# Start-up order of the input and bias loads, and the order of the GpSimd steps in the final pair loop

A Trainium2 kernel in raw Bass, reviewed for correctness before it was run.

## The reference

~~~python
import numpy as np
import jax
import jax.numpy as jnp
def _softmax(x, axis=-1):
    return jax.nn.softmax(x, axis=axis)
def _gelu(x):
    return jax.nn.gelu(x, approximate=True)
def _silu(x):
    return jax.nn.silu(x)
def _sigmoid(x):
    return jax.nn.sigmoid(x)
def _layernorm(x, axis=-1, eps=1e-05):
    m = jnp.mean(x, axis=axis, keepdims=True)
    v = jnp.var(x, axis=axis, keepdims=True)
    return (x - m) / jnp.sqrt(v + eps)
def _scatter_add(tgt, idx, src, axis=0):
    return tgt.at[idx].add(src)
def _segment_sum(src, seg, n):
    return jax.ops.segment_sum(src, seg, n)
kernel_name = 'mk_gnn_preln_d2_gnn_r32_379704'
def setup_inputs(seed: int=0):
    np.random.seed(seed)
    _w = jnp.asarray
    def _rec_inputs():
        import jax
        import jax.numpy as jnp
        _gk = jax.random.key(seed)
        x = -0.0006008 + 1.001 * jax.random.normal(jax.random.fold_in(_gk, 1), (3125, 256), jnp.float32)
        _s = jax.random.randint(jax.random.fold_in(_gk, 2), (25000,), 0, 3125, jnp.int32)
        _d = jax.random.randint(jax.random.fold_in(_gk, 3), (25000,), 0, 3125, jnp.int32)
        _loop = jnp.arange(3125, dtype=jnp.int32)
        src = jnp.concatenate([_s, _d, _loop])
        dst = jnp.concatenate([_d, _s, _loop])
        _o = jnp.argsort(dst, stable=True)
        src = src[_o]
        dst = dst[_o]
        edge_type_2 = jax.random.randint(jax.random.fold_in(_gk, 12), (53125,), 0, 2, jnp.int32)
        edge_weight = jax.random.uniform(jax.random.fold_in(_gk, 13), (53125,), jnp.float32, 0.0, 1)
        return (x, src, dst, edge_type_2, edge_weight)
    x, src, dst, edge_type_2, edge_weight = _rec_inputs()
    def _L0_gnn_setup():
        import jax, jax.numpy as jnp
        import numpy as np
        N_NODES = 10000
        N_EDGES = 10000
        D = 256
        D_OUT = 256
        NUM_REL = 2
        key = jax.random.key(seed)
        ks = jax.random.split(key, 16)
        s = 1.0 / np.sqrt(D)
        inp = {}
        inp['feat'] = jax.random.normal(ks[0], (N_NODES, D), dtype=jnp.float32)
        inp['src'] = jax.random.randint(ks[1], (N_EDGES,), 0, N_NODES, dtype=jnp.int32)
        inp['dst'] = jax.random.randint(ks[2], (N_EDGES,), 0, N_NODES, dtype=jnp.int32)
        inp['rel'] = jax.random.randint(ks[3], (N_EDGES,), 0, NUM_REL, dtype=jnp.int32)
        inp['W_rel'] = jax.random.normal(ks[4], (NUM_REL, D, D), dtype=jnp.float32) * s
        inp['b_rel'] = jax.random.normal(ks[5], (NUM_REL, D), dtype=jnp.float32) * s
        inp['W_ih'] = jax.random.normal(ks[6], (4 * D, D), dtype=jnp.float32) * s
        inp['b_ih'] = jax.random.normal(ks[7], (4 * D,), dtype=jnp.float32) * s
        inp['b_hh'] = jax.random.normal(ks[8], (4 * D,), dtype=jnp.float32) * s
        h = D // 2
        inp['W1'] = jax.random.normal(ks[9], (h, D), dtype=jnp.float32) * s
        inp['b1'] = jax.random.normal(ks[10], (h,), dtype=jnp.float32) * s
        inp['W2'] = jax.random.normal(ks[11], (h, h), dtype=jnp.float32) * (1.0 / np.sqrt(h))
        inp['b2'] = jax.random.normal(ks[12], (h,), dtype=jnp.float32) * (1.0 / np.sqrt(h))
        inp['W3'] = jax.random.normal(ks[13], (D_OUT, h), dtype=jnp.float32) * (1.0 / np.sqrt(h))
        inp['b3'] = jax.random.normal(ks[14], (D_OUT,), dtype=jnp.float32) * (1.0 / np.sqrt(h))
        return inp
    _L0_gnn_all = _L0_gnn_setup()
    _L0_gnn_in = {k: v for k, v in _L0_gnn_all.items() if k in ('W_rel', 'b_rel', 'W_ih', 'b_ih', 'b_hh', 'W1', 'b1', 'W2', 'b2', 'W3', 'b3')}
    del _L0_gnn_all
    def _L1_gnn_setup():
        import jax, jax.numpy as jnp
        import numpy as np
        N_NODES = 3125
        N_EDGES = 100000
        DIM_IN = 256
        DIM_OUT = 256
        key = jax.random.key(seed)
        ks = jax.random.split(key, 8)
        feat_in = jax.random.normal(ks[0], (N_NODES, DIM_IN), dtype=jnp.float32)
        edge_row = jax.random.randint(ks[1], (N_EDGES,), 0, N_NODES, dtype=jnp.int32)
        edge_col = jax.random.randint(ks[2], (N_EDGES,), 0, N_NODES, dtype=jnp.int32)
        edge_val = jax.random.uniform(ks[3], (N_EDGES,), dtype=jnp.float32)
        s1 = 1.0 / np.sqrt(DIM_IN)
        s2 = 1.0 / np.sqrt(DIM_OUT)
        W1 = jax.random.normal(ks[4], (DIM_IN, DIM_OUT), dtype=jnp.float32) * s1
        b1 = jnp.zeros((DIM_OUT,), dtype=jnp.float32)
        W2 = jax.random.normal(ks[5], (DIM_OUT, DIM_OUT), dtype=jnp.float32) * s2
        b2 = jnp.zeros((DIM_OUT,), dtype=jnp.float32)
        eps = jnp.zeros((1,), dtype=jnp.float32)
        offset = jnp.zeros((DIM_OUT,), dtype=jnp.float32)
        scale = jnp.ones((DIM_OUT,), dtype=jnp.float32)
        return {'feat_in': feat_in, 'edge_row': edge_row, 'edge_col': edge_col, 'edge_val': edge_val, 'W1': W1, 'b1': b1, 'W2': W2, 'b2': b2, 'eps': eps, 'offset': offset, 'scale': scale}
    _L1_gnn_all = _L1_gnn_setup()
    _L1_gnn_in = {k: v for k, v in _L1_gnn_all.items() if k in ('W1', 'b1', 'W2', 'b2', 'eps', 'offset', 'scale')}
    del _L1_gnn_all
    return {'x': x, 'src': src, 'dst': dst, 'edge_type_2': edge_type_2, 'edge_weight': edge_weight, 'L0_gnn_W_rel': _L0_gnn_in['W_rel'], 'L0_gnn_b_rel': _L0_gnn_in['b_rel'], 'L0_gnn_W_ih': _L0_gnn_in['W_ih'], 'L0_gnn_b_ih': _L0_gnn_in['b_ih'], 'L0_gnn_b_hh': _L0_gnn_in['b_hh'], 'L0_gnn_W1': _L0_gnn_in['W1'], 'L0_gnn_b1': _L0_gnn_in['b1'], 'L0_gnn_W2': _L0_gnn_in['W2'], 'L0_gnn_b2': _L0_gnn_in['b2'], 'L0_gnn_W3': _L0_gnn_in['W3'], 'L0_gnn_b3': _L0_gnn_in['b3'], 'L1_gnn_W1': _L1_gnn_in['W1'], 'L1_gnn_b1': _L1_gnn_in['b1'], 'L1_gnn_W2': _L1_gnn_in['W2'], 'L1_gnn_b2': _L1_gnn_in['b2'], 'L1_gnn_eps': _L1_gnn_in['eps'], 'L1_gnn_offset': _L1_gnn_in['offset'], 'L1_gnn_scale': _L1_gnn_in['scale']}
def reference(x, src, dst, edge_type_2, edge_weight, L0_gnn_W_rel, L0_gnn_b_rel, L0_gnn_W_ih, L0_gnn_b_ih, L0_gnn_b_hh, L0_gnn_W1, L0_gnn_b1, L0_gnn_W2, L0_gnn_b2, L0_gnn_W3, L0_gnn_b3, L1_gnn_W1, L1_gnn_b1, L1_gnn_W2, L1_gnn_b2, L1_gnn_eps, L1_gnn_offset, L1_gnn_scale):
    import jax
    import jax.numpy as jnp
    def _L0_gnn_ref(feat, src, dst, rel, W_rel, b_rel, W_ih, b_ih, b_hh, W1, b1, W2, b2, W3, b3):
        import jax, jax.numpy as jnp
        import numpy as np
        N_NODES = 10000
        N_EDGES = 10000
        D = 256
        D_OUT = 256
        NUM_REL = 2
        n_nodes = feat.shape[0]
        S = feat[src]
        def edge_nn(x, W, b):
            h = jax.nn.relu(x @ W.T + b)
            return jax.nn.relu(h @ W.T + b)
        msgs = jnp.zeros_like(S)
        for r in range(W_rel.shape[0]):
            msgs = jnp.where((rel == r)[:, None], edge_nn(S, W_rel[r], b_rel[r]), msgs)
        agg = jax.ops.segment_sum(msgs, dst, num_segments=n_nodes)
        gates = agg @ W_ih.T + b_ih + b_hh
        i, f, g, o = jnp.split(gates, 4, axis=-1)
        c = jax.nn.sigmoid(i) * jnp.tanh(g)
        hn = jax.nn.sigmoid(o) * jnp.tanh(c)
        x = jax.nn.relu(hn @ W1.T + b1)
        x = jax.nn.relu(x @ W2.T + b2)
        return x @ W3.T + b3
    def _L1_gnn_ref(feat_in, edge_row, edge_col, edge_val, W1, b1, W2, b2, eps, offset, scale):
        import jax, jax.numpy as jnp
        import numpy as np
        N_NODES = 3125
        N_EDGES = 100000
        DIM_IN = 256
        DIM_OUT = 256
        msg = edge_val[:, None] * feat_in[edge_col]
        aggr = jax.ops.segment_sum(msg, edge_row, num_segments=feat_in.shape[0])
        aggr = aggr + (1.0 + eps) * feat_in
        h = jnp.maximum(aggr @ W1 + b1, 0.0) @ W2 + b2
        h = jnp.maximum(h, 0.0)
        mean = jnp.mean(h, axis=1, keepdims=True)
        var = jnp.var(h, axis=1, keepdims=True) + 1e-10
        return (h - mean) * scale * jax.lax.rsqrt(var) + offset
    h = jnp.maximum(_layernorm(x, axis=-1), 0.0)
    x = x + _L0_gnn_ref(h, src, dst, edge_type_2, L0_gnn_W_rel, L0_gnn_b_rel, L0_gnn_W_ih, L0_gnn_b_ih, L0_gnn_b_hh, L0_gnn_W1, L0_gnn_b1, L0_gnn_W2, L0_gnn_b2, L0_gnn_W3, L0_gnn_b3)
    h = jnp.maximum(_layernorm(x, axis=-1), 0.0)
    x = x + _L1_gnn_ref(h, src, dst, edge_weight, L1_gnn_W1, L1_gnn_b1, L1_gnn_W2, L1_gnn_b2, L1_gnn_eps, L1_gnn_offset, L1_gnn_scale)
    return x
_drawn_inputs = setup_inputs
def setup_inputs(seed=0):
    import zlib
    import numpy as np
    out = dict(_drawn_inputs(seed))
    spreads = {'L1_gnn_b1': (0.0, 0.382),
     'L1_gnn_b2': (0.0, 0.1),
     'L1_gnn_offset': (0.0, 0.1),
     'L1_gnn_scale': (1.0, 0.2)}
    factors = {'L0_gnn_b_ih': 8.0, 'L0_gnn_b_hh': 8.0}
    for name, (base, spread) in spreads.items():
        noise = np.random.default_rng([zlib.crc32(name.encode()), seed]).standard_normal(out[name].shape)
        drawn = base * np.exp(spread * noise) if base else spread * noise
        out[name] = jnp.asarray(drawn.astype(out[name].dtype))
    for name, factor in factors.items():
        out[name] = (out[name] * factor).astype(out[name].dtype)
    return out
~~~

## The kernel before

This version passed the check below.

Parts that the change does not touch are left out, as marked.

~~~python
from contextlib import ExitStack
import concourse.bass as bass
from concourse import mybir
P = 128
F32 = mybir.dt.float32
I32 = mybir.dt.int32
ALU = mybir.AluOpType
ACT = mybir.ActivationFunctionType
AX = mybir.AxisListType
GROUP = 8
ACCS = 4
LAG = 3
def gnn_kernel(nc, x, src, dst, edge_type_2, edge_weight, W_rel, b_rel, W_ih, b_ih, b_hh, W1, b1, W2, b2,
               W3, b3, G_W1, G_b1, G_W2, G_b2, G_eps, G_offset, G_scale, out):
    NODES, D = x.shape
    EDGES = src.shape[0]
    NT = -(-NODES // P)
    LAST = NODES - (NT - 1) * P
    ET = -(-EDGES // P)
    NG = ET // GROUP
    NPAIR = NG // 2
    ROWS = NT * P + P
    KD = D // P
    assert D == 256 and NG * GROUP == ET and NG % 2 == 0 and ET <= 512 and NPAIR == NT + 1
    assert ROWS == 26 * P and b1.shape[0] == P
    EC = -(-ET // P)
    FULL = (EC - 1) * P
    RT = ET - FULL
    PART = EDGES - (ET - 1) * P
    ZROW = 2 * NODES
    FLAG = NG
    ctx = ExitStack()
    with ctx:
        def sb(name, shape, dt=F32):
            return ctx.enter_context(nc.sbuf_tensor(name, shape, dt))
        def sem(name):
            return ctx.enter_context(nc.semaphore(name))
        msg_table = nc.dram_tensor("msg_table", [2 * NODES + 1, D], F32).ap()
        g_table = nc.dram_tensor("g_table", [ROWS, D], F32).ap()
        acc = [nc.dram_tensor(f"acc{k}", [ROWS, D], F32).ap() for k in range(ACCS)]
# ... lines 41 to 50 left out
        zeros = sb("zeros", [P, D])
        rel_raw = sb("rel_raw", [P, 2, KD, D])
        relT = sb("relT", [P, 2, KD, D])
        ih_raw = sb("ih_raw", [P, 6, D])
# ... lines 55 to 63 left out
        NB = 22
# ... lines 65 to 67 left out
        gate_half = sb("gate_half", [P, 8])
        brel_b = sb("brel_b", [P, 2, D])
        b3_row = sb("b3_row", [1, D])
        b2_row = sb("b2_row", [1, D])
# ... lines 72 to 74 left out
        eps_b = sb("eps_b", [P, 1])
        xr = sb("xr", [P, NT, D])
        aggT = sb("aggT", [P, KD, ROWS])
        e_int = sb("e_int", [P, 3, EC, P], I32)
# ... lines 79 to 113 left out
        oh = sb("oh", [P, 2, GROUP, P])
        tg = sb("tg", [P, 6, P])
        cell = sb("cell", [P, 2, P])
        tcell = sb("tcell", [P, 2, P])
        hn = sb("hn", [P, 2, P])
        x1T = sb("x1T", [P, P])
        x2T = sb("x2T", [P, P])
        grow = sb("grow", [P, D])
        gsc = sb("gsc", [P, D])
        onep = sb("onep", [P, 1])
        wloc = sb("wloc", [P, GROUP])
        scol = sb("scol", [P, 2, GROUP])
        same = sb("same", [P, 2, GROUP, P])
        ohw = oh
        prior = sb("prior", [P, GROUP, P])
        dup = sb("dup", [P, GROUP])
        sidx_f = sb("sidx_f", [P, GROUP])
        sidx = sb("sidx", [P, ET], I32)
        sx = sb("sx", [P, 2, GROUP], I32)
        m_sb = sb("m_sb", [P, 2, GROUP, P])
        hwin = sb("hwin", [P, 2, D])
        comb = sb("comb", [P, 2, GROUP, D])
        fa = [msgs[:, q].rearrange("p (k u) d -> p k u d", k=ACCS) for q in range(2)]
        def pair_of(buffer, slot):
            return buffer.rearrange("p a b -> p (a b)")[:, slot * 2 * D:(slot + 1) * 2 * D].rearrange("p (u d) -> p u d", u=2)
        f_s01 = pair_of(comb[:, 0], 0)
        f_s23 = [pair_of(comb[:, 0], 1 + q) for q in range(2)]
        f_tot = [pair_of(comb[:, 1], q) for q in range(2)]
        f_rT = [pair_of(comb[:, 1], 2 + q) for q in range(2)]
        f_r = [pair_of(oh[:, 0], q) for q in range(2)]
        f_n = pair_of(oh[:, 1], 0)
        f_q = [pair_of(same[:, 0], q) for q in range(2)]
        f_o = [pair_of(same[:, 1], q) for q in range(2)]
        bank = [ctx.enter_context(nc.psum_tensor(f"bank{i}", [P, 512], F32)) for i in range(8)]
        s_xin = [sem(f"s_xin{i}") for i in range(3)]
        s_edges = sem("s_edges"); s_wrel = sem("s_wrel"); s_bias = sem("s_bias"); s_wts = sem("s_wts")
        s_pad = sem("s_pad"); s_zero = sem("s_zero"); s_zrow = sem("s_zrow"); s_aggz = sem("s_aggz")
        s_const = sem("s_const"); s_const_step = sem("s_const_step")
        s_relps = sem("s_relps"); s_relT = sem("s_relT")
        s_ef = sem("s_ef"); s_eps_ps = sem("s_eps_ps"); s_eT = sem("s_eT")
        s_base_ps = sem("s_base_ps"); s_base = sem("s_base"); s_prep = sem("s_prep")
        s_viol = sem("s_viol"); s_ctrl = sem("s_ctrl"); s_gidx = sem("s_gidx")
        s_wps = sem("s_wps"); s_wT = sem("s_wT"); s_gb = sem("s_gb")
        s_stats0 = sem("s_stats0"); s_aggr0 = sem("s_aggr0"); s_veps0 = sem("s_veps0"); s_rstd0 = sem("s_rstd0")
        s_mv_of = sem("s_mv_of"); s_mrs0 = sem("s_mrs0"); s_nbias0 = sem("s_nbias0")
        s_stats = sem("s_stats"); s_aggr = sem("s_aggr"); s_veps = sem("s_veps"); s_rstd = sem("s_rstd"); s_nbias = sem("s_nbias")
        s_hrow = sem("s_hrow"); s_tr = sem("s_tr"); s_hT = sem("s_hT"); s_a = sem("s_a"); s_mid = sem("s_mid")
        s_b = sem("s_b"); s_ysum = sem("s_ysum"); s_yrow = sem("s_yrow")
        s_ystored = [sem(f"s_ystored{r}") for r in range(2)]
        s_staged = [sem(f"s_staged{b}") for b in range(2)]
        s_gathered = [sem(f"s_gathered{b}") for b in range(2)]
        s_oh = sem("s_oh"); s_summed = sem("s_summed"); s_added = sem("s_added")
        s_gates = sem("s_gates"); s_tg = sem("s_tg"); s_cell = sem("s_cell"); s_tcell = sem("s_tcell")
        s_hn = sem("s_hn"); s_w1 = sem("s_w1"); s_x1 = sem("s_x1"); s_w2 = sem("s_w2"); s_x2 = sem("s_x2")
        s_w3 = sem("s_w3"); s_xr = sem("s_xr"); s_hrow1 = sem("s_hrow1")
        s_tr1 = sem("s_tr1"); s_hT1 = sem("s_hT1"); s_g = sem("s_g"); s_grow = sem("s_grow"); s_gsc = sem("s_gsc")
        s_off = sem("s_off")
        s_gstored = sem("s_gstored"); s_acc0 = sem("s_acc0")
        g_staged = sem("g_staged"); g_gathered = sem("g_gathered"); g_loc = sem("g_loc"); g_oh = sem("g_oh")
        g_summed = sem("g_summed"); g_added = sem("g_added")
        s_scol = sem("s_scol"); s_srow = sem("s_srow"); s_same = sem("s_same"); s_eq = sem("s_eq")
        s_ohw = sem("s_ohw"); s_prior = sem("s_prior"); s_dup = sem("s_dup"); s_dupm = sem("s_dupm")
        s_sidx = sem("s_sidx"); s_m = sem("s_m"); s_mcopied = sem("s_mcopied"); s_comb = sem("s_comb")
        s_combsb = sem("s_combsb")
        s_hwin = [sem(f"s_hwin{b}") for b in range(2)]
        s_passed = sem("s_passed")
        s_scattered = [sem(f"s_scattered{k}") for k in range(ACCS)]
        s_sstaged = [sem(f"s_sstaged{b}") for b in range(2)]
        g_staged2 = sem("g_staged2"); g_gathered2 = sem("g_gathered2")
        f_loaded = [sem(f"f_loaded{q}") for q in range(2)]
        l_s23 = sem("l_s23"); l_s01 = sem("l_s01"); l_tot = sem("l_tot"); l_turned = sem("l_turned")
        l_rT = sem("l_rT"); l_prod = sem("l_prod"); l_r = sem("l_r"); l_stats = sem("l_stats")
        l_aggr = sem("l_aggr"); l_veps = sem("l_veps"); l_rstd = sem("l_rstd"); l_mrs = sem("l_mrs")
        l_nbias = sem("l_nbias"); l_n = sem("l_n"); l_q = sem("l_q"); l_out = sem("l_out")
        l_stored = [sem(f"l_stored{q}") for q in range(2)]
        go_aggr = sem("go_aggr"); go_scale = sem("go_scale"); go_gather = sem("go_gather")
        go_windows = sem("go_windows"); go_stage = sem("go_stage")
        block = ctx.enter_context(nc.Block())
        NPT = (NT + 1) // 2
        assert NT == 2 * NPT - 1 and NPT % 2 == 1
        X_LOADS = [(0, 3), (3, 10), (10, NT - 1)]
        LEAD = X_LOADS[0][1]
        MID = 8
        N_CLEARED = 16 * (NT * (ACCS - 1) + ACCS + 2)
        NSLOT = 7
        def flag_of(e):
            e.wait_ge(s_ctrl, 2)
            return e.value_load(ctrl[0:1, FLAG:FLAG + 1], min_val=0, max_val=1)
        @block.sync
        def _(sp):
            for i, (a, b) in enumerate(X_LOADS):
                sp.dma_start(xr[:, a:b, :], x[a * P:b * P, :].rearrange("(t p) d -> p t d", p=P)).then_inc(s_xin[i], 16)
                if i == 0:
                    for r in range(2):
                        sp.dma_start(rel_raw[:, r], W_rel[r].rearrange("(c p) i -> p c i", p=P)).then_inc(s_wrel, 16)
            sp.wait_ge(s_pad, 3)
            sp.dma_start(xr[0:LAST, NT - 1, :], x[(NT - 1) * P:NODES, :]).then_inc(s_xin[2], 16)
            for n, a in enumerate((src, dst, edge_type_2, edge_weight)):
                e, c = (e_int[:, n], None) if n < 3 else (e_w, None)
                sp.dma_start(e[:, 0:EC - 1, :], a[0:FULL * P].rearrange("(c p e) -> p c e", p=P, e=P)).then_inc(s_edges, 16)
                sp.dma_start(e[0:RT - 1, EC - 1, :], a[FULL * P:(ET - 1) * P].rearrange("(p e) -> p e", e=P)).then_inc(s_edges, 16)
                sp.dma_start(e[RT - 1:RT, EC - 1, 0:PART], a[(ET - 1) * P:EDGES].unsqueeze(0)).then_inc(s_edges, 16)
                if n < 2:
                    sp.dma_start(e[RT - 1:RT, EC - 1, PART:P], a[EDGES - (P - PART):EDGES].unsqueeze(0)).then_inc(s_edges, 16)
            loads = [(ih_raw[:, 0:2, :], W_ih[0:D, :].rearrange("(c p) i -> p c i", p=P)),
                     (ih_raw[:, 2:6, :], W_ih[2 * D:4 * D, :].rearrange("(c p) i -> p c i", p=P)),
                     (w1_raw[:, :], W1), (w2_raw[:, :], W2),
                     (w3_raw[:, :, :], W3.rearrange("(c p) i -> p c i", p=P)),
                     (gw1[:, :, :], G_W1.rearrange("(k p) o -> p k o", p=P)),
                     (gw2[:, :, :], G_W2.rearrange("(k p) o -> p k o", p=P)),
                     (b3_row[:, :], b3.unsqueeze(0)),
                     (b2_row[:, :], G_b2.unsqueeze(0)),
                     (gb1_b[:, :], G_b1.unsqueeze(0).to_broadcast([P, D])),
                     (scale_b[:, :], G_scale.unsqueeze(0).to_broadcast([P, D])),
                     (offset_b[:, :], G_offset.unsqueeze(0).to_broadcast([P, D])),
                     (eps_b[:, :], G_eps.unsqueeze(0).to_broadcast([P, 1]))]
            for to, of in loads:
                sp.dma_start(to, of).then_inc(s_wts, 16)
            assert len(loads) == N_WTS
            sp.dma_start(msg_table[ZROW:ZROW + 1, :], zeros[0:1, :]).then_inc(s_zrow, 16)
            def store_messages(t, rows):
                for r in range(2):
                    sp.wait_ge(s_yrow, t * 2 + (r + 1))
                    sp.dma_start(msg_table[bass.ds(t * P + r * NODES, rows), :],
                                 yrow[0:rows, r, :]).then_inc(s_ystored[r], 16)
            with sp.Fori(0, NT - 1) as t:
                store_messages(t, P)
            sp.wait_ge(s_gidx, 1)
            for b in range(2):
                sp.dma_start(ix[:, b, :], gidx[:, b * GROUP:(b + 1) * GROUP]).then_inc(s_staged[b], 16)
            store_messages(NT - 1, LAST)
            def store_g(w, rows):
                sp.wait_ge(s_grow, w + 1)
                sp.dma_start(g_table[bass.ds(w * P, P), :], grow[:, :]).then_inc(s_gstored, 16)
                sp.wait_ge(s_gsc, w + 1)
                sp.dma_start(acc[0][bass.ds(w * P, rows), :], gsc[0:rows, :]).then_inc(s_acc0, 16)
            def clear_rows(w):
                for k in range(1, ACCS):
                    sp.dma_start(acc[k][bass.ds(w * P, P), :], zeros[:, :]).then_inc(s_zero, 16)
            def clear_spare_rows():
                for to in [acc[k][NT * P:ROWS, :] for k in range(ACCS)] + [g_table[NT * P:ROWS, :]]:
                    sp.dma_start(to, zeros[:, :]).then_inc(s_zero, 16)
                sp.dma_start(acc[0][NODES:NT * P, :], zeros[0:NT * P - NODES, :]).then_inc(s_zero, 16)
            def stage_rows(i, b):
                sp.wait_ge(s_sidx, i * 2 + b + 1)
                sp.sem_inc(go_stage, 1)
                sp.wait_ge(s_passed, i * (2 * GROUP) + (b * GROUP + ACCS))
                sp.sem_inc(go_stage, 1)
                sp.dma_start(sx[:, b, :], sidx[:, bass.ds(i * (2 * GROUP) + b * GROUP, GROUP)]).then_inc(s_sstaged[b], 16)
            flag = flag_of(sp)
            with sp.If(flag < 1):
                def stage(i):
                    for b in range(2):
                        sp.wait_ge(s_gathered[b], i * (16 * GROUP))
                        sp.dma_start(ix[:, b, :], gidx[:, bass.ds(i * (2 * GROUP) + b * GROUP, GROUP)]).then_inc(s_staged[b], 16)
                with sp.Fori(0, LAG + 1) as i:
                    stage(i + 1)
                    clear_rows(i)
                with sp.Fori(LAG + 1, NPAIR - 1) as i:
                    stage(i + 1)
                    clear_rows(i)
                    store_g(i - (LAG + 1), P)
                clear_spare_rows()
                for w in range(NPAIR - LAG - 2, NT - 1):
                    store_g(w, P)
                store_g(NT - 1, LAST)
                sp.wait_ge(s_gstored, 16 * NT)
                sp.wait_ge(s_zero, N_CLEARED)
                def load_window(i, b):
                    base = sp.value_load(ctrl[0:1, bass.ds(i * 2 + b, 1)], min_val=0, max_val=NODES - 1)
                    sp.wait_ge(s_comb, i * 4 + (2 * b + 2))
                    sp.dma_start(hwin[:, b, :], g_table[bass.ds(base, P), :]).then_inc(s_hwin[b], 16)
                load_window(0, 0)
                with sp.Fori(0, NPAIR - 1) as i:
                    load_window(i, 1)
                    stage_rows(i, 0)
                    load_window(i + 1, 0)
                    stage_rows(i, 1)
                load_window(NPAIR - 1, 1)
                stage_rows(NPAIR - 1, 0)
                stage_rows(NPAIR - 1, 1)
            with sp.Else():
                with sp.Fori(0, NT) as w:
                    clear_rows(w)
                clear_spare_rows()
# ... lines 299 to 341 left out
        def _(pool):
            pool.memset(zeros[:, :], 0.0)
            pool.memset(e_int[0:RT, 2, EC - 1, :], 2).then_inc(s_pad, 1)
            pool.memset(e_w[0:RT, EC - 1, :], 0.0).then_inc(s_pad, 1)
            pool.memset(xr[:, NT - 1, :], 0.0).then_inc(s_pad, 1)
            pool.memset(ident[:, :], 0.0)
            pool.memset(row0[:, :], 0.0)
# ... lines 349 to 387 left out
                    pool.indirect_dma_start(msgs[:, b, j, :], None, table,
                                            bass.IndirectOffsetOnAxis(ap=ix[:, index, j:j + 1], axis=0)).then_inc(signal, 16)
            def scatter(i, b):
                pool.wait_ge(s_sstaged[b], i * 16 + 16)
                for j in range(GROUP):
                    k = j % ACCS
                    if j % (GROUP // 2) == 0:
                        pool.wait_ge(s_combsb, i * 4 + (2 * b + j // (GROUP // 2) + 3))
                    if k == 0:
                        pool.wait_ge(s_acc0, 16 * NT)
                    pool.wait_ge(s_scattered[k], i * 64 + (32 * b + 16 * (j // ACCS)))
                    pool.sem_inc(s_passed, 1)
                    pool.indirect_dma_start(acc[k], bass.IndirectOffsetOnAxis(ap=sx[:, b, j:j + 1], axis=0),
                                            comb[:, b, j, :], None, compute_op=ALU.add).then_inc(s_scattered[k], 16)
            def scale_bias(n, which):
                pool.wait_ge(s_aggr, n + 1)
                pool.sem_inc(go_scale, 1)
                pool.tensor_scalar(veps[:, which:which + 1], mv[:, which, 1:2], 1e-5, None, ALU.add).then_inc(s_veps, 1)
                pool.wait_ge(s_veps, n + 1)
                pool.tensor_tensor(rstd[:, which:which + 1], veps[:, which:which + 1], minus_half[:, 0:1], ALU.pow).then_inc(s_rstd, 1)
                pool.wait_ge(s_rstd, n + 1)
                pool.sem_inc(go_scale, 1)
                pool.tensor_scalar(nbias[:, which:which + 1], mv[:, which, 0:1], rstd[:, which:which + 1], -1.0,
                                   ALU.mult, ALU.mult).then_inc(s_nbias, 1)
            for r in range(2):
                pool.wait_ge(s_ystored[r], 16 * NT)
            pool.wait_ge(s_zrow, 16)
            flag = flag_of(pool)
            with pool.If(flag < 1):
                def gather_pair(i, v):
                    for b in range(2):
                        pool.wait_ge(s_staged[b], i * 16 + 16)
                        pool.wait_ge(s_summed, i * 2 + b + 1)
                        pool.sem_inc(go_gather, 1)
                        gather(msg_table, b, b, s_gathered[b], 0, GROUP // 2)
                        if b == 1 and v is not None:
                            scale_bias(v, 1)
                        gather(msg_table, b, b, s_gathered[b], GROUP // 2, GROUP)
                for i in range(LAG + 1):
                    gather_pair(i, None)
                with pool.Fori(LAG + 1, NPAIR) as i:
                    gather_pair(i, i - (LAG + 1))
                for w in range(NPAIR - LAG - 1, NT):
                    scale_bias(w, 1)
                with pool.Fori(0, NPAIR) as i:
                    scatter(i, 0)
                    scatter(i, 1)
            with pool.Else():
                with pool.Fori(0, NG) as g:
                    pool.wait_ge(g_staged, g * 16 + 16)
                    pool.wait_ge(g_summed, g * NT)
                    pool.sem_inc(go_gather, 1)
                    gather(msg_table, 0, 0, g_gathered)
                with pool.Fori(0, NT) as w:
                    scale_bias(w, 1)
                with pool.Fori(0, NPAIR) as i:
                    for b in range(2):
                        pool.wait_ge(s_gstored, 16 * NT)
                        pool.wait_ge(g_staged2, i * 32 + (16 * b + 16))
                        pool.wait_ge(s_comb, i * 4 + (2 * b + 4))
                        pool.sem_inc(go_gather, 1)
                        gather(g_table, 1, 1, g_gathered2)
                        scatter(i, b)
            pool.nop()
            def sum23(p, q, n):
                pool.wait_ge(f_loaded[q], (p - q) * (8 * ACCS) + 16 * ACCS)
                pool.wait_ge(l_tot, p + 1)
                pool.tensor_tensor(f_s23[q][:, 0:n, :], fa[q][:, 2, 0:n, :], fa[q][:, 3, 0:n, :], ALU.add).then_inc(l_s23, 1)
            def row_scale(p, q, n):
                pool.wait_ge(l_n, p)
                pool.wait_ge(l_aggr, p + 1)
                pool.sem_inc(go_scale, 1)
                mean, var = (mv[:, 0:n, c:c + 1].rearrange("p t a -> p (t a)") for c in range(2))
                pool.tensor_scalar(veps[:, 0:n], var, 1e-10, None, ALU.add).then_inc(l_veps, 1)
                pool.wait_ge(l_veps, p + 1)
                pool.tensor_tensor(rstd[:, 0:n], veps[:, 0:n], minus_half[:, 0:n], ALU.pow).then_inc(l_rstd, 1)
                pool.wait_ge(l_rstd, p + 1)
                pool.tensor_tensor(mrs[:, 0:n], mean, rstd[:, 0:n], ALU.mult).then_inc(l_mrs, 1)
                pool.wait_ge(l_mrs, p + 1)
                pool.sem_inc(go_scale, 1)
                pool.tensor_scalar(nbias[:, 0:n], mrs[:, 0:n], -1.0, None, ALU.mult).then_inc(l_nbias, 1)
            def times_scale(p, q, n):
                pool.wait_ge(l_n, p + 1)
                pool.wait_ge(l_out, p)
                pool.tensor_tensor(f_q[q][:, 0:n, :], f_n[:, 0:n, :], scale_b[:, :].unsqueeze(1).to_broadcast([P, n, D]),
                                   ALU.mult).then_inc(l_q, 1)
            sum23(0, 0, 2)
            sum23(1, 1, 2)
            with pool.Fori(0, NPT // 2 - 1) as i:
                for q in range(2):
                    row_scale(i * 2 + q, q, 2)
                    times_scale(i * 2 + q, q, 2)
                    sum23(i * 2 + (q + 2), q, 2)
            row_scale(NPT - 3, 0, 2)
            times_scale(NPT - 3, 0, 2)
            sum23(NPT - 1, 0, 1)
            row_scale(NPT - 2, 1, 2)
            times_scale(NPT - 2, 1, 2)
            row_scale(NPT - 1, 0, 1)
            times_scale(NPT - 1, 0, 1)
        @block.scalar
        def _(act):
            act.dma_start(bias_rows[0:4, :], b_rel.rearrange("r (k p) -> (r k) p", p=P)).then_inc(s_bias, 16)
            act.dma_start(bias_rows[4:12, :], b_ih.rearrange("(k p) -> k p", p=P)).then_inc(s_bias, 16)
            act.dma_start(bias_rows[12:20, :], b_hh.rearrange("(k p) -> k p", p=P)).then_inc(s_bias, 16)
            act.dma_start(bias_rows[20:21, :], b1.unsqueeze(0)).then_inc(s_bias, 16)
            act.dma_start(bias_rows[21:22, :], b2.unsqueeze(0)).then_inc(s_bias, 16)
            act.dma_start(brel_b[:, :, :], b_rel.unsqueeze(0).to_broadcast([P, 2, D])).then_inc(s_bias, 16)
            def norm_row(t):
                act.wait_ge(s_tr, t)
                act.wait_ge(s_nbias0, t + 1)
                act.activation(hrow[:, :], xr[:, bass.ds(t, 1), :].rearrange("p a d -> p (a d)"), ACT.Relu,
                               bias=nbias0[:, bass.ds(t, 1)], scale=rstd0[:, bass.ds(t, 1)]).then_inc(s_hrow, 1)
            def copy_hT(t):
                act.wait_ge(s_tr, t + 1)
                act.wait_ge(s_a, t * 2)
                act.copy(hT[:, :, :].rearrange("p k n -> p (k n)"), bank[0][:, 0:D]).then_inc(s_hT, 1)
            def mid(t, r):
                act.wait_ge(s_a, t * 2 + (r + 1))
                act.wait_ge(s_b, t * 2)
                for o in range(KD):
                    last = act.activation(midT[:, r, o, :], bank[2 + r][:, o * P:(o + 1) * P], ACT.Relu,
                                          bias=bias[:, 2 * r + o:2 * r + o + 1])
                last.then_inc(s_mid, 1)
            def messages(t, r):
                act.wait_ge(s_ysum, t * 2 + (r + 1))
                act.wait_ge(s_ystored[r], t * 16)
                act.activation(yrow[:, r, :], ysum[:, r, :], ACT.Relu).then_inc(s_yrow, 1)
            norm_row(0)
            copy_hT(0)
            act.wait_ge(s_relT, 3)
            def table_tile(t, before, more):
                if more:
                    norm_row(t + 1)
                if before is not None:
                    messages(before, 1)
                mid(t, 0)
                mid(t, 1)
                if more:
                    copy_hT(t + 1)
                messages(t, 0)
            table_tile(0, None, True)
            with act.Fori(1, NT - 1) as t:
                table_tile(t, t - 1, True)
            table_tile(NT - 1, NT - 2, False)
            messages(NT - 1, 1)
            def gates(w):
                act.wait_ge(s_gates, w + 1)
                act.wait_ge(s_hn, w)
                for c in range(6):
                    half = c // 2 != 1
                    col = (0, 1, 4, 5, 6, 7)[c]
                    last = act.activation(tg[:, c, :], bank[2 + c // 4][:, (c % 4) * P:(c % 4 + 1) * P], ACT.Tanh,
                                          bias=(gate_half if half else gate_bias)[:, col:col + 1],
                                          scale=0.5 if half else 1.0)
                last.then_inc(s_tg, 1)
            def cell_tanh(w):
                act.wait_ge(s_cell, w + 1)
                act.wait_ge(s_hn, w)
                act.activation(tcell[:, :, :].rearrange("p k n -> p (k n)"), cell[:, :, :].rearrange("p k n -> p (k n)"),
                               ACT.Tanh, scale=0.5).then_inc(s_tcell, 1)
            def mlp1(w):
                act.wait_ge(s_w1, w + 1)
                act.wait_ge(s_w2, w)
                act.activation(x1T[:, :], bank[4][:, 0:P], ACT.Relu, bias=bias[:, 20:21], scale=0.5).then_inc(s_x1, 1)
            def mlp2(w):
                act.wait_ge(s_w2, w + 1)
                act.wait_ge(s_w3, w)
                act.activation(x2T[:, :], bank[4][:, P:2 * P], ACT.Relu, bias=bias[:, 21:22]).then_inc(s_x2, 1)
            def norm_row1(w):
                act.wait_ge(s_tr1, w)
                act.wait_ge(s_nbias, w + 1)
                act.activation(hrow[:, :], xr[:, bass.ds(w, 1), :].rearrange("p a d -> p (a d)"), ACT.Relu,
                               bias=nbias[:, 1:2], scale=rstd[:, 1:2]).then_inc(s_hrow1, 1)
            def copy_hT1(w):
                act.wait_ge(s_tr1, w + 1)
                act.wait_ge(s_g, w)
                act.copy(hT[:, :, :].rearrange("p k n -> p (k n)"), bank[6][:, 0:D]).then_inc(s_hT1, 1)
            def g_rows(w):
                act.wait_ge(s_gsc, w + 1)
                act.wait_ge(s_gstored, w * 16)
                act.copy(grow[:, :], bank[7][:, 0:D]).then_inc(s_grow, 1)
            def node_tile(w, v):
                if w is not None:
                    gates(w)
                    cell_tanh(w)
                if v is not None:
                    norm_row1(v)
                if w is not None:
                    mlp1(w)
                if v is not None:
                    copy_hT1(v)
                    g_rows(v)
                if w is not None:
                    mlp2(w)
            def copy_m(i, b):
                act.wait_ge(s_m, i * 2 + (b + 2))
                act.wait_ge(s_comb, i * 4 + (2 * b + 2))
# ... lines 586 to 649 left out
        def _(dve):
            def stats(v, n, which, applied, count, summed=None):
                dve.wait_ge(s_xin[0], 16)
                dve.wait_ge(applied, count)
                if summed is not None:
# ... lines 655 to 659 left out
            def x_tile(t):
                return xr[:, bass.ds(t, 1), :].rearrange("p a d -> p (a d)")
            def stats0(t):
                dve.wait_ge(s_aggr0, t)
# ... lines 664 to 669 left out
                dve.tensor_copy(mv0[:, bass.ds(t, 1), :].rearrange("p a s -> p (a s)"), mv_of[:, :]).then_inc(s_aggr0, 1)
            dve.wait_ge(s_xin[0], 16)
            dve.sem_inc(go_aggr, 1)
            for t in range(LEAD):
# ... lines 674 to 684 left out
            def edge_columns():
                for n, to in enumerate((srcT, dstT, typT)):
                    dve.wait_ge(s_eps_ps, n + 1)
                    dve.tensor_copy(to[:, :], bank[(6, 7, 1)[n]][:, 0:ET]).then_inc(s_eT, 1)
# ... lines 689 to 713 left out
                step(dve.tensor_tensor(loc[:, :, :], dstT[:, :].rearrange("p (g j) -> p g j", j=GROUP),
                                       base_f[:, :].unsqueeze(2).to_broadcast([P, NG, GROUP]), ALU.subtract))
                step(dve.tensor_reduce(chk[:, 0:1], loc[:, :, :].rearrange("p g j -> p (g j)"), AX.X, ALU.max))
                step(dve.tensor_reduce(chk[:, 1:2], loc[:, :, :].rearrange("p g j -> p (g j)"), AX.X, ALU.min))
# ... lines 718 to 745 left out
            def add_bias(t, r):
                dve.wait_ge(s_b, t * 2 + (r + 1))
                dve.wait_ge(s_yrow, t * 2)
                dve.tensor_tensor(ysum[:, r, :], bank[4 + r][:, 0:D], brel_b[:, r, :], ALU.add).then_inc(s_ysum, 1)
            def table_tile(t, ahead=True):
                if ahead:
                    stats0(t + LEAD)
                add_bias(t, 0)
                add_bias(t, 1)
            dve.wait_ge(s_bias, 16 * 6)
            dve.wait_ge(s_xin[1], 16)
            dve.sem_inc(go_aggr, 1)
            with dve.Fori(0, X_LOADS[1][1] - LEAD) as t:
                table_tile(t)
            dve.wait_ge(s_xin[2], 32)
            dve.sem_inc(go_aggr, 1)
            with dve.Fori(X_LOADS[1][1] - LEAD, MID) as t:
                table_tile(t)
            slots = edge_columns()
# ... lines 765 to 773 left out
            def one_hot(i, b):
                dve.wait_ge(s_summed, i * 2 + (b + 1))
                dve.tensor_tensor(oh[:, b, :, :], iota_row[:, :].unsqueeze(1).to_broadcast([P, GROUP, P]),
                                  loc[:, bass.ds(i * 2 + b, 1), :].rearrange("p a j -> p (a j)").unsqueeze(2).to_broadcast([P, GROUP, P]),
                                  ALU.is_equal).then_inc(s_oh, 1)
            def add_window(i, b):
# ... lines 780 to 808 left out
            def same_source(i, b, used):
# ... lines 810 to 812 left out
                for c in range(2):
                    last = dve.tensor_tensor(same[:, b, 4 * c:4 * c + 4, :], bank[c][:, :].rearrange("p (j e) -> p j e", e=P),
                                             scol[:, b, 4 * c:4 * c + 4].unsqueeze(2).to_broadcast([P, 4, P]), ALU.is_equal)
                last.then_inc(s_same, 1)
            def scatter_rows(i, b):
                dve.wait_ge(s_same, i * 2 + (b + 1))
                dve.wait_ge(s_dup, i * 2 + b)
                dve.tensor_tensor(prior[:, :, :], same[:, b], earlier[:, :].unsqueeze(1).to_broadcast([P, GROUP, P]),
                                  ALU.mult).then_inc(s_prior, 1)
                dve.wait_ge(s_prior, i * 2 + (b + 1))
# ... lines 823 to 830 left out
            def weigh(i, b, what, sem_in, used):
                dve.wait_ge(sem_in, i * 2 + (b + 1))
                dve.wait_ge(*used(i, b))
                wcol = wT[:, bass.ds(i * (2 * GROUP) + b * GROUP, GROUP)].unsqueeze(2).to_broadcast([P, GROUP, P])
                dve.tensor_tensor(ohw[:, b], what, wcol, ALU.mult).then_inc(s_ohw, 1)
            dve.wait_ge(s_wT, 6)
            flag = flag_of(dve)
            with dve.If(flag < 1):
# ... lines 839 to 870 left out
                def group_round(i, b, more):
                    if more:
                        sources(*((i, 1) if b == 0 else (i + 1, 0)), i * 2 + b)
                    dve.wait_ge(*used(i, b))
                    dve.tensor_tensor(ohw[:, b], iota_row[:, :].unsqueeze(1).to_broadcast([P, GROUP, P]),
                                      loc[:, bass.ds(i * 2 + b, 1), :].rearrange("p a j -> p (a j)").unsqueeze(2).to_broadcast([P, GROUP, P]),
                                      ALU.is_equal).then_inc(s_eq, 1)
                    same_source(i, b, used)
# ... lines 879 to 885 left out
            with dve.Else():
                with dve.Fori(0, NG) as g:
                    with dve.Fori(0, NT) as w:
                        k = g * NT + w
                        dve.wait_ge(g_oh, k)
                        dve.tensor_tensor(wloc[:, :], dstT[:, bass.ds(g * GROUP, GROUP)],
                                          wbase[:, bass.ds(w, 1)].to_broadcast([P, GROUP]), ALU.subtract).then_inc(g_loc, 1)
                        dve.wait_ge(g_loc, k + 1)
                        dve.wait_ge(g_summed, k)
                        dve.tensor_tensor(oh[:, 0, :, :], iota_row[:, :].unsqueeze(1).to_broadcast([P, GROUP, P]),
                                          wloc[:, :].unsqueeze(2).to_broadcast([P, GROUP, P]), ALU.is_equal).then_inc(g_oh, 1)
                        dve.wait_ge(g_summed, k + 1)
                        dve.wait_ge(g_added, k)
# ... lines 899 to 934 left out
            def add_rows(p, q, n):
                dve.wait_ge(l_q, p + 1)
                dve.wait_ge(l_stored[q], (p - q) * 8)
                dve.tensor_tensor(f_o[q][:, 0:n, :], f_q[q][:, 0:n, :], xr[:, bass.ds(p * 2, n), :], ALU.add).then_inc(l_out, 1)
            def pair_round(p, q, n, before, after):
                if after:
# ... lines 941 to 958 left out
        def _(pe):
            pe.wait_ge(s_const, 1)
            pe.wait_ge(s_wrel, 32)
            for r in range(2):
                for k in range(KD):
                    for c in range(KD):
                        last = pe.transpose(bank[4 + r][:, k * D + c * P:k * D + (c + 1) * P],
                                            rel_raw[:, r, c, k * P:(k + 1) * P], ident[:, :])
                last.then_inc(s_relps, 1)
            pe.wait_ge(s_bias, 16 * 6)
            pe.transpose(bank[6][:, 0:NB], bias_rows[:, :], ident[0:NB, 0:NB]).then_inc(s_relps, 1)
            def turn(t):
# ... lines 971 to 1110 left out
            def source_rows(i, b):
                pe.wait_ge(s_scol, i * 2 + (b + 1))
                pe.wait_ge(s_same, i * 2 + b)
                for j in range(GROUP):
                    last = pe.transpose(bank[j // 4][:, (j % 4) * P:(j % 4 + 1) * P],
                                        scol[:, b, j:j + 1].to_broadcast([P, P]), ident[:, :])
                last.then_inc(s_srow, 1)
            def rows_out(i, b, lhs, rhs):
# ... lines 1119 to 1231 left out
N_WTS = 13
_INS = ['x', 'src', 'dst', 'edge_type_2', 'edge_weight', 'L0_gnn_W_rel', 'L0_gnn_b_rel', 'L0_gnn_W_ih', 'L0_gnn_b_ih',
        'L0_gnn_b_hh', 'L0_gnn_W1', 'L0_gnn_b1', 'L0_gnn_W2', 'L0_gnn_b2', 'L0_gnn_W3', 'L0_gnn_b3', 'L1_gnn_W1',
        'L1_gnn_b1', 'L1_gnn_W2', 'L1_gnn_b2', 'L1_gnn_eps', 'L1_gnn_offset', 'L1_gnn_scale']
def kernel(**inputs):
# ... lines 1237 to 1242 left out
    for name in _INS:
        a = _np.ascontiguousarray(inputs[name])
        arrays[f"in_{name}_dram"] = a
        args.append(nc.dram_tensor(f"in_{name}_dram", a.shape, _mybir.dt.from_np(a.dtype), kind="ExternalInput").ap())
    shape = inputs['x'].shape
    args.append(nc.dram_tensor("out_0_dram", shape, _mybir.dt.float32, kind="ExternalOutput").ap())
# ... lines 1249 to 1252 left out
~~~

## The change

The change reshapes traffic at both ends of the kernel. At the start, the sync queue loads the first three node tiles and the relation weights, then holds back the two large remaining `x` loads until part of the small bias loads on the scalar queue have landed; the broadcast of `b_rel` moves up to second place among those. At the end, GpSimd adds accumulators 2 and 3 of pair p+2 before it works on the row statistics and scale of pair p, so that the next pair's partial sum is ready earlier. The arithmetic is unchanged.

~~~diff
--- before.py
+++ after.py
@@ -200,13 +200,17 @@
             e.wait_ge(s_ctrl, 2)
             return e.value_load(ctrl[0:1, FLAG:FLAG + 1], min_val=0, max_val=1)
         @block.sync
         def _(sp):
-            for i, (a, b) in enumerate(X_LOADS):
-                sp.dma_start(xr[:, a:b, :], x[a * P:b * P, :].rearrange("(t p) d -> p t d", p=P)).then_inc(s_xin[i], 16)
-                if i == 0:
-                    for r in range(2):
-                        sp.dma_start(rel_raw[:, r], W_rel[r].rearrange("(c p) i -> p c i", p=P)).then_inc(s_wrel, 16)
+            def load_x(n):
+                a, b = X_LOADS[n]
+                sp.dma_start(xr[:, a:b, :], x[a * P:b * P, :].rearrange("(t p) d -> p t d", p=P)).then_inc(s_xin[n], 16)
+            load_x(0)
+            for r in range(2):
+                sp.dma_start(rel_raw[:, r], W_rel[r].rearrange("(c p) i -> p c i", p=P)).then_inc(s_wrel, 16)
+            sp.wait_ge(s_bias, 16 * 3)
+            load_x(1)
+            load_x(2)
             sp.wait_ge(s_pad, 3)
             sp.dma_start(xr[0:LAST, NT - 1, :], x[(NT - 1) * P:NODES, :]).then_inc(s_xin[2], 16)
             for n, a in enumerate((src, dst, edge_type_2, edge_weight)):
                 e, c = (e_int[:, n], None) if n < 3 else (e_w, None)
@@ -474,26 +478,26 @@
             sum23(0, 0, 2)
             sum23(1, 1, 2)
             with pool.Fori(0, NPT // 2 - 1) as i:
                 for q in range(2):
+                    sum23(i * 2 + (q + 2), q, 2)
                     row_scale(i * 2 + q, q, 2)
                     times_scale(i * 2 + q, q, 2)
-                    sum23(i * 2 + (q + 2), q, 2)
+            sum23(NPT - 1, 0, 1)
             row_scale(NPT - 3, 0, 2)
             times_scale(NPT - 3, 0, 2)
-            sum23(NPT - 1, 0, 1)
             row_scale(NPT - 2, 1, 2)
             times_scale(NPT - 2, 1, 2)
             row_scale(NPT - 1, 0, 1)
             times_scale(NPT - 1, 0, 1)
         @block.scalar
         def _(act):
             act.dma_start(bias_rows[0:4, :], b_rel.rearrange("r (k p) -> (r k) p", p=P)).then_inc(s_bias, 16)
+            act.dma_start(brel_b[:, :, :], b_rel.unsqueeze(0).to_broadcast([P, 2, D])).then_inc(s_bias, 16)
             act.dma_start(bias_rows[4:12, :], b_ih.rearrange("(k p) -> k p", p=P)).then_inc(s_bias, 16)
             act.dma_start(bias_rows[12:20, :], b_hh.rearrange("(k p) -> k p", p=P)).then_inc(s_bias, 16)
             act.dma_start(bias_rows[20:21, :], b1.unsqueeze(0)).then_inc(s_bias, 16)
             act.dma_start(bias_rows[21:22, :], b2.unsqueeze(0)).then_inc(s_bias, 16)
-            act.dma_start(brel_b[:, :, :], b_rel.unsqueeze(0).to_broadcast([P, 2, D])).then_inc(s_bias, 16)
             def norm_row(t):
                 act.wait_ge(s_tr, t)
                 act.wait_ge(s_nbias0, t + 1)
                 act.activation(hrow[:, :], xr[:, bass.ds(t, 1), :].rearrange("p a d -> p (a d)"), ACT.Relu,
~~~

## The check

The check is the build for the chip, then a run in the instruction-level simulator with its race detector on. The run must end, and the outputs must be finite and agree with the reference within bounds. The ways it can end:

A. it passes
B. a data race: two accesses to the same memory (SBUF, PSUM or DRAM) that nothing orders, a PSUM bank conflict among them
C. a semaphore race: a wait that different increments can meet, or an increment or clear that is not ordered with a wait and can change what the wait sees
D. deadlock or hang: instructions wait on each other for ever, whether the build finds the cycle, the simulator stops, or the run times out
E. NaN or inf turns up in an output or on the way
F. wrong values: finite, but they differ from the reference by more than the check allows
G. a read of memory that was never written or still holds another tile's data, or an access out of bounds
H. the build refuses the kernel: no space, an operand or instruction that the hardware rules do not allow, or a check of the builder such as low-precision accumulation
I. the chip stops the program with an error

## The review, before the run

**Start-up wait on `s_bias`.**
- This is the place that deserves the least trust. The scalar engine issues six DMAs back to back, each with `.then_inc(s_bias, 16)`, and no wait stands between them. The semaphore ends at 96.
- Every visible older wait asks for all of it: `pe.wait_ge(s_bias, 16 * 6)` and `dve.wait_ge(s_bias, 16 * 6)`. The new `sp.wait_ge(s_bias, 16 * 3)` asks for 48 while up to six transfers are in flight.
- Any three of the six can supply 48. So can partial counts, because a DMA's 16 is made of increments from separate engines. The Trainium skill's DMA page says completion is not FIFO per issuing engine, and that two in-flight DMAs sharing a semaphore can satisfy a wait before the earlier one has landed.
- Moving `brel_b` to second place suggests that 48 is meant as "the first three in program order". Nothing establishes that. The three later DMAs are ordered neither with each other nor with SP's wait.
- No data hangs on it. `load_x(1)` and `load_x(2)` write `xr[:, 3:24]` and read only `x`, so values would be right whichever three land first. A detector that requires a wait to have a determined set of increments would still object.
- The visible older code avoids this shape. `s_xin`, `s_staged`, `s_ystored` and `s_scattered` are split per slot, and `s_wrel` is awaited at its full 32.

**Other start-up points.**
- No hang: the six scalar DMAs are the first instructions of their block and wait for nothing.
- `s_xin[2]` still gets 16 from `load_x(2)` and 16 from the last tile; DVE waits for 32.
- The last-tile load still follows `s_pad >= 3`, so the memset of `xr[:, NT - 1, :]` precedes it.
- Shapes and destinations of the reordered bias loads are unchanged, and `brel_b` readers wait for 96.

**Final loop on GpSimd.**
- NODES = 3125 gives NT = 25 and NPT = 13. The loop covers p = 0..9 and issues `sum23` for 2..11. The tail issues `sum23(12, 0, 1)`, then rows 10, 11 and 12. Each pair still occurs once, with the same `q` and `n`.
- `f_s23[q]` has two slots. `sum23(p+2)` waits for `l_tot >= p+3`. The passing version's `l_tot >= 1` before the first sum implies a prefilled count, most likely 2, so the wait means the total of pair p has been taken. That total precedes the statistics of pair p, hence `row_scale(p)`, so the move closes no cycle through DVE.
- `f_loaded[q]` advances 64 per pair: `(p - q) * 32 + 64` is 64, 128 and so on for each `q`. This matches four loads of 16.
- `f_s23` sits in slots 1 and 2 of `comb[:, 0]`, disjoint from `f_s01`, `f_tot`, `f_rT`, `f_q` and `f_o`.
- `row_scale` and `times_scale` keep their own waits on `l_n`, `l_aggr` and `l_out`, and their relative order.
- Doubtful: if SP stores pair p before it loads pair p+2, then `sum23(p+2)` waits for a load behind a store that needs `times_scale(p)`, which now comes later on GpSimd. That would hang. The SP code is not shown; a two-slot prefetch normally issues the load first.
- - Also unseen: an overwrite of `f_r[q]` might have leaned on `l_s23(p+2)` coming after `times_scale(p)`. Direct waits or `add_rows(p)` probably cover it.

**Numerics, space, build.** Operands and operations are the same, no allocation is added, and no new instruction form appears.

Chances: A 0.18, B 0.04, C 0.66, D 0.09, E 0.005, F 0.01, G 0.005, H 0.01, I 0.00.

Forecast: C

## The result

The version failed with a semaphore race.

~~~text
SemaphoreRace: SP (I-56) waits for semaphore $105 s_bias >= 48, which can be met by Activation (I-1557) (incremented it to 16), Activation (I-1558) (incremented it to 32), Activation (I-1559) (incremented it to 48) and also by Activation (I-1560) (incremented it to 64), Activation (I-1561) (incremented it to 80), Activation (I-1562) (incremented it to 96): on hardware the wait may pass after either.
~~~

## The repair

A later version passed the same check. Against the failing version:

~~~diff
--- before.py
+++ after.py
@@ -201,19 +201,19 @@
             return e.value_load(ctrl[0:1, FLAG:FLAG + 1], min_val=0, max_val=1)
         @block.sync
         def _(sp):
             def load_x(n):
                 a, b = X_LOADS[n]
                 sp.dma_start(xr[:, a:b, :], x[a * P:b * P, :].rearrange("(t p) d -> p t d", p=P)).then_inc(s_xin[n], 16)
             load_x(0)
             for r in range(2):
                 sp.dma_start(rel_raw[:, r], W_rel[r].rearrange("(c p) i -> p c i", p=P)).then_inc(s_wrel, 16)
-            sp.wait_ge(s_bias, 16 * 3)
+            sp.wait_ge(s_bias, 16 * 6)
             load_x(1)
             load_x(2)
             sp.wait_ge(s_pad, 3)
             sp.dma_start(xr[0:LAST, NT - 1, :], x[(NT - 1) * P:NODES, :]).then_inc(s_xin[2], 16)
             for n, a in enumerate((src, dst, edge_type_2, edge_weight)):
                 e, c = (e_int[:, n], None) if n < 3 else (e_w, None)
                 sp.dma_start(e[:, 0:EC - 1, :], a[0:FULL * P].rearrange("(c p e) -> p c e", p=P, e=P)).then_inc(s_edges, 16)
                 sp.dma_start(e[0:RT - 1, EC - 1, :], a[FULL * P:(ET - 1) * P].rearrange("(p e) -> p e", e=P)).then_inc(s_edges, 16)
                 sp.dma_start(e[RT - 1:RT, EC - 1, 0:PART], a[(ET - 1) * P:EDGES].unsqueeze(0)).then_inc(s_edges, 16)
~~~

## Why

The fault is one line in the sync block: `sp.wait_ge(s_bias, 16 * 3)`. The semaphore it reads is raised by six DMAs at the head of the scalar block. Each ends in `.then_inc(s_bias, 16)`, and none is held by a wait between them. All six can therefore be in flight together, and their sum is 96.

The message repeats this arithmetic. It lists six Activation instructions, I-1557 to I-1562, bringing the count to 16, 32, 48, 64, 80 and 96. In code order these are the six scalar DMAs: `bias_rows[0:4, :]`, `brel_b`, `bias_rows[4:12, :]`, `bias_rows[12:20, :]`, `bias_rows[20:21, :]` and `bias_rows[21:22, :]`.

A wait for 48 reads as "the first three", but the semaphore only counts and does not record whose increment arrived. Nothing stops the fourth, fifth or sixth transfer from completing before one of the first three. The tool therefore reports that the wait "can be met by" the first three "and also by" the last three. It stops there and reports no data race.

The older version had no such wait. Its visible waits on this semaphore, `pe.wait_ge(s_bias, 16 * 6)` and `dve.wait_ge(s_bias, 16 * 6)`, ask for the full sum, which has only one meaning: everything has landed.

The repair changes that single line to `sp.wait_ge(s_bias, 16 * 6)`. At 96 no later increment is outstanding, so the wait is met only when all six are complete. This removes the ambiguity itself and does not merely hide it from the check. The price is that `load_x(1)` and `load_x(2)` now wait for all six small loads instead of about half of them. No timing is shown, so whether the staging still pays is not settled.

The rest of the change has nothing to do with the failure. The repair's diff leaves these as they were, and the repaired version passed:
- the `load_x` helper and the split of the `x` loads;
- the move of the `brel_b` load to second place;
- the move of `sum23(i * 2 + (q + 2), q, 2)` ahead of `row_scale` and `times_scale`, and of `sum23(NPT - 1, 0, 1)` ahead of the tail.

The pass also answers the review's open question about the final loop: the new GpSimd order neither hangs nor races in the simulator.

If the intent was to hold the `x` loads behind only three of the loads, a separate semaphore for those three, awaited at its own full 48, would say so. PE, which reads all of `bias_rows`, would then have to wait on both semaphores. This is not run.

## On a chip

In the code shown, wrong values are unlikely: the two loads directly behind the wait write `xr[:, 3:24]` from `x` and use none of the bias data, while the visible readers of that data on PE and DVE wait for 96. What would vary on a chip is when the wait passes, since the Trainium skill's DMA page says that DMAs from one issuing engine need not complete in FIFO order and that partial counts of several in-flight DMAs can add up to a threshold. That the variation is harmless rests on the printed code only; no run on a chip is shown.

## The review in hindsight

The review was right. The deciding step was to count the increments on `s_bias` (six of 16, ending at 96), see that no wait separates the six DMAs, and set the new threshold of 48 against that: "Any three of the six can supply 48." It also kept apart the two questions that are easily merged. It found no data hanging on the wait, and still forecast the semaphore race because the set of increments was undetermined.

Its largest remaining doubt, a store placed ahead of a load on SP in the final loop, was marked as resting on code not shown. The repaired version keeps that GpSimd order and passed, so the doubt came to nothing.

## What to carry to other kernels

When a change adds a wait on an existing semaphore raised by DMAs that nothing orders, list every increment that can have been issued by that point, landed or still in flight, and check that the threshold is their full sum. A threshold below the sum does not mean "the first few in program order" when the increments come from DMAs that nothing orders. The checker rejected this wait although, in the code shown, it only paced traffic, so where nothing orders the DMAs with each other or with the wait, either wait for the full count or give the awaited subset its own semaphore, awaited at its full count (the latter was not run here).
